# Cross attention, time mixing, causal and rotated attention, two mixture-of-experts layers

A Trainium2 kernel in raw Bass, and a series of changes to it. Each change is traced through the code, then its result is given.

The kernel keeps 1024 tokens in SBUF as eight tiles of 128 and carries them through cross attention, time mixing, a first expert layer, a decoder with causal and cross attention, an attention with learned rotations, and a second expert layer. The five engines run separate instruction streams, and named semaphores alone order them. Matrix products that need more precision are split into a rounded high part and a low remainder, and Pool computes many of the remainders. Before the rotated attention, Pool splits the `Whel`, `WqD` and `WkD` weights and fills `ones`, while the vector engine writes bias rows into `bias_at`, which is `ph[0]`, `ph[1]` and `pl[0]`, buffers that the first expert layer has released. The tensor engine's `rotate` adds each bias by a matmul against `ones`, then three products of high and low parts.

## The inputs

The reference program's inputs, by name, type and shape:

~~~text
x: float32 [32, 32, 128]
ctx_1024: float32 [32, 257, 128]
L0_attn_Wk: float32 [128, 128]
L0_attn_Wv: float32 [128, 128]
L0_attn_Wr: float32 [128, 128]
L0_attn_Wo: float32 [128, 128]
L0_attn_time_decay: float32 [128]
L0_attn_time_first: float32 [128]
L0_attn_time_mix_key: float32 [128]
L0_attn_time_mix_value: float32 [128]
L0_attn_time_mix_receptance: float32 [128]
L0_ffn_shared_up: float32 [512, 128]
L0_ffn_shared_gate: float32 [512, 128]
L0_ffn_shared_down: float32 [128, 512]
L0_ffn_routed_up: float32 [7, 512, 128]
L0_ffn_routed_gate: float32 [7, 512, 128]
L0_ffn_routed_down: float32 [7, 128, 512]
L0_ffn_router_w: float32 [7, 128]
L1_xattn_w1: float32 [128, 512]
L1_xattn_b1: float32 [512]
L1_xattn_w2: float32 [512, 128]
L1_xattn_b2: float32 [128]
L1_xattn_g1: float32 [128]
L1_xattn_beta1: float32 [128]
L1_xattn_g2: float32 [128]
L1_xattn_beta2: float32 [128]
L1_xattn_g3: float32 [128]
L1_xattn_beta3: float32 [128]
L1_attn_Wq: float32 [128, 128]
L1_attn_bq: float32 [128]
L1_attn_Wk: float32 [128, 128]
L1_attn_bk: float32 [128]
L1_attn_Wv: float32 [128, 128]
L1_attn_bv: float32 [128]
L1_attn_Wo: float32 [128, 128]
L1_attn_bo: float32 [128]
L1_attn_Whel: float32 [16, 64, 8]
L1_attn_bhel: float32 [16, 64]
L1_ffn_gate: float32 [128, 16]
L1_ffn_W1: float32 [16, 128, 256]
L1_ffn_b1: float32 [16, 256]
L1_ffn_W2: float32 [16, 256, 128]
L1_ffn_b2: float32 [16, 128]
~~~

## The kernel

This version passes the check below. Parts that the changes do not touch are left out, as marked.

~~~python
import math
from contextlib import ExitStack
import concourse.bass as bass
from concourse import mybir
F32 = mybir.dt.float32
F32R = mybir.dt.float32r
BF16 = mybir.dt.bfloat16
I32 = mybir.dt.int32
ALU = mybir.AluOpType
ACT = mybir.ActivationFunctionType
AX = mybir.AxisListType
P = 128
NSEQ, T, D = 32, 32, 128
NT = NSEQ * T // P
HT = NT // 2
HN = HT * P
SPT = P // T
SPH = SPT * HT
S = 257
EPS = 1e-5
NE0, FF0, TOP0 = 8, 512, 2
NE1, FF1, TOP1 = 16, 256, 3
FFD = 512
NH, HD, HP = 16, 8, 32
NEG = -1e38
LN2 = math.log(2.0)
QF = float(HD) ** 0.5 / HP
VECS = [("tmk", 1), ("tmv", 1), ("tmr", 1), ("td", 1), ("tf", 1), ("db1", FFD // P), ("bqE", 2), ("bkE", 2), ("bqD", 4), ("bkD", 4),
        ("b1m", NE1 * FF1 // P)]
MATS = [("Wk", D), ("Wv", D), ("Wr", D), ("Wo", D), ("router", NE0 - 1), ("dw1", FFD), ("dw2", FFD),
        ("WqE", D), ("WkE", D), ("WvT", D), ("WoT", D), ("Whel", NH // 2 * 2 * P), ("WqD", 4 * P), ("WkD", 4 * P),
        ("gate", NE1)]
ROWS = [("g1", D), ("be1", D), ("g2", D), ("be2", D), ("g3", D), ("be3", D), ("b2", D), ("bv", D), ("bo", D)]
CONSTS = [("ident", P), ("causal", P), ("seq4", SPT), ("slot4", SPT * HD), ("biaslo", 1), ("maskA", 1), ("maskB", 1),
          ("newseq", T), ("rev0", NE0 - 1), ("rev1", NE1), ("sel0", NE0 + 1), ("sel1", NE1)]
def offsets(table):
    at, out = 0, {}
    for name, width in table:
        out[name] = (at, width)
        at += width
    return out, at
VEC_AT, VEC_W = offsets(VECS)
MAT_AT, MAT_W = offsets(MATS)
ROW_AT, ROW_W = offsets(ROWS)
CON_AT, CON_W = offsets(CONSTS)
def build(nc, d):
    with ExitStack() as ctx:
        def sb(name, shape, dt=F32):
            return ctx.enter_context(nc.sbuf_tensor(name, shape, dt))
        def sem(name):
            return ctx.enter_context(nc.semaphore(name))
        turn = [ctx.enter_context(nc.psum_tensor(f"turn{k}", [P, 512], F32)) for k in range(2)]
        pair = [ctx.enter_context(nc.psum_tensor(f"pair{k}", [P, 2, 512], F32)) for k in range(3)]
# ... lines 54 to 63 left out
        X = sb("X", [P, NT, D])
        Y = sb("Y", [P, NT, D])
        Y2b = sb("Y2b", [P, NT * D + 8])
        Y2 = Y2b[:, 0:NT * D].rearrange("p (t h) -> p t h", t=NT)
        YT = sb("YT", [P, NT * P])
# ... lines 69 to 75 left out
        with nc.sbuf_tensor("arena", [P, NSEQ * (S + 2 * D)], F32) as arena:
# ... lines 77 to 95 left out
        def slot(k, n=1):
            return work[:, k * HN:(k + n) * HN]
        def vcol(name, k=0, n=1):
            return vec[:, VEC_AT[name][0] + k:VEC_AT[name][0] + k + n]
        def mcol(name, k=0, n=None):
            a, w = MAT_AT[name]
            return mat[:, a + k:a + k + (w if n is None else n)]
        def rcol(name):
            return row[:, ROW_AT[name][0]:ROW_AT[name][0] + D]
        def ccol(name):
            return con[:, CON_AT[name][0]:CON_AT[name][0] + CON_AT[name][1]]
        def half(buf, h):
            return buf[:, h * HT:(h + 1) * HT, :].rearrange("p t h -> p (t h)")
        def yt(h):
            return YT[:, h * HN:(h + 1) * HN]
        def blk(ap, i):
            return ap[:, i * P:(i + 1) * P]
        ident = ccol("ident")
        cprobs = lambda t: work[:, t * 260:t * 260 + S]
# ... lines 115 to 124 left out
        moe_copy = lambda h: slot(5 + h)
        g3f = work[0:3 * NE1, 7 * HN:9 * HN]
        sprob, spT, smask = (lambda h: slot(11 + h)), (lambda h: slot(13 + h)), (lambda h: slot(15 + h))
        hid = lambda h: slot(4 * h, 4)
        HEL = [(u // 4, u % 4) for u in range(8)]
        aslot = lambda k: arena[:, k * HN:(k + 1) * HN]
        rot = lambda n: aslot(n % 8)
        dot_q, dot_k = (lambda u: aslot(8 + u % 2)), (lambda u, k: aslot(10 + 2 * k + u % 2))
        rslot = lambda k: arena_r[:, k * HN:(k + 1) * HN]
        qe_h, qe_l = (lambda h, w: rslot(22 + 4 * h + 2 * w)), (lambda h, w: rslot(23 + 4 * h + 2 * w))
        sq = lambda m: slot(4 + 2 * (m % 2), 2)
        n2 = lambda m: slot(8 + m % 2)
        sx, ex, ets = (lambda u: slot(10 + u % 2)), (lambda u: slot(12 + u % 2)), (lambda u: slot(14 + u % 2))
        oT = lambda h: slot(16)
        hsum, hm = (lambda u: hstat[:, 16 * (u % 2):16 * (u % 2) + 16]), hstat[:, 32:48]
        vb_at = [Y2b[:, 0:HN], Y2b[:, HN:2 * HN], arena[:, 30 * HN:31 * HN], arena[:, 31 * HN:32 * HN],
                 wraw[:, 0:HN], wraw[:, HN:2 * HN], wraw[:, 2 * HN:3 * HN], slot(17)]
        vb = lambda t: vb_at[t]
        bias_at, ones = [ph[0], ph[1], pl[0]], pl[1]
        def hel_bias(k):
            r, c = (0, k) if k < 12 else (32, k - 12)
            return bias_at[c // 4][r:r + 2, (c % 4) * P:(c % 4 + 1) * P], ones[r:r + 2, :]
        def own_banks(rows):
            return pair[2][rows, :, :].rearrange("p j (i k t) -> p j i k t", i=2, k=2)[:, :, :, :, rows]
        def own_scores(u, p, rows):
            return sx(u)[rows, :].rearrange("p (i j k t) -> p j i k t", i=4, j=2, k=2)[:, :, 2 * p:2 * p + 2]
        def whel(parts, k):
            return parts[k // 12][:, (k % 12) * P:(k % 12 + 1) * P]
        def parts_of(w):
            return gpart[:, 0:NT * 3 * w].rearrange("p (t n) -> p t n", t=NT)
        x_loaded, con_loaded, par_loaded, zl_loaded = sem("x_loaded"), sem("con_loaded"), sem("par_loaded"), sem("zl_loaded")
        z_loaded = [sem(f"z_loaded{t}") for t in range(NT)]
        dve_step, act_step, pool_step = sem("dve_step"), sem("act_step"), sem("pool_step")
        const_ready = sem("const_ready")
        eps_ready, n_var, n_inv = sem("eps_ready"), sem("n_var"), sem("n_inv")
        tok_ready = sem("tok_ready")
        tr_done = sem("tr_done")
        feat_ready = sem("feat_ready")
        y_hi, y_lo = sem("y_hi"), sem("y_lo")
        c_scores, c_max, c_probs, c_last, c_ptr, c_pT, c_out, c_x = (
            sem("c_" + n) for n in ("scores", "max", "probs", "last", "ptr", "pT", "out", "x"))
        r_decay = sem("r_decay")
        r_ymix, r_mix, r_kvr, r_kv, r_er, r_max, r_arg, r_parg, r_exp, r_ev, r_rw, r_out = (
            sem("r_" + n) for n in ("ymix", "mix", "kvr", "kv", "er", "max", "arg", "parg", "exp", "ev", "rw", "out"))
        m_logits, m_shift, m_exp, m_parts, m_gT, m_g3 = (
            sem("m_" + n) for n in ("logits", "shift", "exp", "parts", "gT", "g3"))
        a_scores, a_masked, a_prob, a_out, a_y2 = (sem("a_" + n) for n in ("scores", "masked", "prob", "out", "y2"))
        f_h, f_relu, f_out, f_sum = (sem("f_" + n) for n in ("h", "relu", "out", "sum"))
        h_w, bias_loaded, h_bias = sem("h_w"), sem("bias_loaded"), sem("h_bias")
        h_e, h_eh, h_ec, h_hel, h_sq, h_n2, h_inv, h_norm, h_d, h_dq, h_dk, h_v, h_vb = (
            sem("h_" + n) for n in ("e", "eh", "ec", "hel", "sq", "n2", "inv", "norm", "d", "dq", "dk", "v", "vb"))
        h_s, h_sxa, h_sxd, h_sub, h_exp, h_sum, h_et, h_ets, h_pv, h_o, h_out, h_x = (
            sem("h_" + n) for n in ("s", "sxa", "sxd", "sub", "exp", "sum", "et", "ets", "pv", "o", "out", "x"))
        moe = [{n: sem(f"moe{k}_{n}") for n in (
            "wload", "whi", "wsplit", "gbc", "xcm", "xch", "xcp", "gate", "mm", "act", "mul", "hi", "prod", "down",
            "accdone", "copied", "back", "x")} for k in range(2)]
        stored = sem("stored")
        NF0, NF1 = FF0 // P, FF1 // P
        STEPS0 = [(k, h, f) for k in range(2) for h in range(2) for f in range(NF0)]
        STEPS1 = [(k, h, f) for k in range(4) for h in range(2) for f in range(NF1)]
        FREE0 = {"mul": 2, "prod": 4, "down": 2, "xcm": 2, "mm": 2 * NF0}
        FREE1 = {"mul": 2 * NF1, "prod": 4, "down": 4, "act": 4}
        WC = FF0
        WCH0, WCH1 = W0C // WC, W1C // WC
        ph4 = [b[:, 0:HN] for b in ph] + [b[:, W1C:W1C + HN] for b in wh]
        pl4 = [b[:, 0:HN] for b in pl] + [b[:, W1C:W1C + HN] for b in wl]
        def bodies(eng, n, body):
            with eng.Fori(0, n - 1) as i:
                body(i, False)
            body(n - 1, True)
        def own_wait(eng):
            eng.nop(nofuse=True)
        block = ctx.enter_context(nc.Block())
        @block.sync
        def _(sp):
# ... lines 200 to 210 left out
            for k, (w, cols, n) in enumerate(((d["w0"], W0C, NE0), (d["w1"], W1C, NE1 // 2))):
                m = moe[k]
                if k == 1:
                    sp.wait_ge(moe[0]["wsplit"], NE0 * WCH0)
                    sp.dma_start(wraw[0:34, :], d["hbias"]).then_inc(bias_loaded, 16)
                    sp.wait_ge(h_pv, len(HEL))
                sp.dma_start(wraw[:, 0:cols], w[0]).then_inc(m["wload"], 16)
# ... lines 218 to 222 left out
            for h in range(2):
                sp.wait_ge(moe[1]["x"], h + 1)
                sp.dma_start(ov[:, h * HT:(h + 1) * HT, :], X[:, h * HT:(h + 1) * HT, :]).then_inc(stored, 16)
            sp.wait_ge(stored, 32)
        @block.tensor
        def _(pe):
            turns = [0]
            def turn4(src):
# ... lines 231 to 235 left out
                for i in range(HT):
                    last = pe.transpose(blk(bank[n % 2], i), src(i), ident)
                last.then_inc(tr_done, 1)
                return n + 1
            def mm3(out, ah, al, bh, bl, start, stop):
                pe.matmul(out, ah, bh, start=start, stop=False)
                pe.matmul(out, ah, bl, start=False, stop=False)
                return pe.matmul(out, al, bh, start=False, stop=stop)
            def cross(call):
                def scores(t):
                    u = NT * call + t
                    pe.wait_ge(z_loaded[t], 32)
                    if u >= 2:
                        pe.wait_ge(c_last, u - 1)
                    for j in range(SPT):
                        b = SPT * t + j
                        last = pe.matmul(bank[2 + u % 2][T * j:T * j + T, 0:S], YT[:, b * T:(b + 1) * T], zT[:, b, :],
                                         start=True, stop=True)
                    last.then_inc(c_scores, 1)
                def turn_probs(t):
                    u = NT * call + t
                    pe.wait_ge(c_last, u + 1)
                    if u >= 2:
                        pe.wait_ge(c_pT, u - 1)
                    b = bank[4 + u % 2]
                    for c in range(2):
                        pe.transpose(blk(b, c), blk(cprobs(t), c), ident)
                    pe.transpose(b[0:SPT, 2 * P:3 * P], clast(t), ident).then_inc(c_ptr, 1)
                def weigh(t):
                    u = NT * call + t
                    pe.wait_ge(c_pT, u + 1)
                    if u >= 2:
                        pe.wait_ge(c_x, u - 1)
                    o = bank[6 + u % 2]
                    pe.matmul(o[:, 0:D], clastT(t), zlast[:, t, :], start=True, stop=False, skip_group_check=True)
                    for j in range(SPT):
                        for c in range(2):
                            last = pe.matmul(o[T * j:T * j + T, 0:D], cpT(t)[:, c * P + T * j:c * P + T * j + T],
                                             z[:, SPT * t + j, c, :], start=False, stop=c == 1, skip_group_check=True)
                    last.then_inc(c_out, 1)
                scores(0)
                scores(1)
                for t in range(NT + 1):
                    if t < NT:
                        turn_probs(t)
                    if t + 2 < NT:
                        scores(t + 2)
                    if t >= 1:
                        weigh(t - 1)
# ... lines 285 to 294 left out
            def close(acc, rows, m):
                for h in range(2):
                    last = pe.matmul(acc[h], zerob[0:rows, :], g3b[0:rows, h * HN:(h + 1) * HN], start=False, stop=True)
                last.then_inc(m["accdone"], 1)
            def turn_back(m):
                for h in range(2):
                    pe.wait_ge(m["copied"], h + 1)
                    for i in range(HT):
                        last = pe.transpose(blk(bank[2 + h], i), blk(moe_copy(h), i), ident)
                    last.then_inc(m["back"], 1)
            acc = [bank[6], bank[7]]
            def moe0():
                m = moe[0]
                ROWS = 3 * NE0
                def spread(expert, un, g):
# ... lines 310 to 312 left out
                    pe.matmul(bank[h], selb[0:ROWS, bass.ds(expert, 1)].to_broadcast([ROWS, P]),
                              g3b[0:ROWS, h * HN:(h + 1) * HN], start=True, stop=True).then_inc(m["gbc"], 1)
                def up(i, q, last=False):
                    k, h, f = STEPS0[q % len(STEPS0)]
                    expert = 2 * i + q // (2 * NF0)
# ... lines 318 to 345 left out
                def body(i, last):
                    for q in range(len(STEPS0)):
                        if not last or q + 2 < len(STEPS0):
                            up(i, q + 2, last)
                        down(i, q)
# ... lines 351 to 353 left out
            def moe1():
# ... lines 355 to 360 left out
                def up(i, q):
# ... lines 362 to 364 left out
                    if f == 0:
# ... lines 366 to 369 left out
                        pe.matmul(bank[h], selb[:, bass.ds(expert + (NE0 + 1), 1)].to_broadcast([3 * NE1, P]),
                                  g3b[:, cols], start=True, stop=True).then_inc(m["gbc"], 1)
                    pe.wait_ge(m["act"], base + q - 3 + FREE1["act"])
                    a = slice((k % 2) * 2 * FF1 + f * P, (k % 2) * 2 * FF1 + (f + 1) * P)
# ... lines 374 to 383 left out
                def body(i, last):
                    for q in range(len(STEPS1)):
                        if not last or q + 3 < len(STEPS1):
                            up(i, q + 3)
                        down(i, q)
# ... lines 389 to 398 left out
            for h in range(2):
# ... lines 400 to 402 left out
                for g, name in enumerate(("Wk", "Wv", "Wr")):
                    pe.wait_ge(r_mix, 3 * h + g + 1)
                    last = pe.matmul(bank[2 + 3 * h + g], mcol(name), rmix(h, g), start=True, stop=True)
                last.then_inc(r_kvr, 1)
            for h in range(2):
                pe.wait_ge(r_rw, h + 1)
                for i in range(HT):
                    last = pe.matmul(blk(bank[2 + h], i), blk(rw(h), i), mcol("Wo"), start=True, stop=True)
                last.then_inc(r_out, 1)
            for h in range(2):
# ... lines 413 to 416 left out
            for h in range(2):
                n = turn4(lambda i: Y[:, h * HT + i, :])
                pe.wait_ge(feat_ready, n)
                for i in range(HT):
                    y = blk(yt(h), i)
                    last = pe.matmul(blk(bank[2 + h], i), y, y, start=True, stop=True)
                last.then_inc(a_scores, 1)
            for h in range(2):
                n = turn4(lambda i: blk(sprob(h), i))
                pe.wait_ge(feat_ready, n)
                for i in range(HT):
                    last = pe.matmul(blk(bank[6 + h], i), blk(spT(h), i), Y[:, h * HT + i, :], start=True, stop=True)
                last.then_inc(a_out, 1)
            for h in range(2):
# ... lines 431 to 434 left out
            for h in range(2):
# ... lines 436 to 439 left out
                for f in range(FFD // P):
                    u = h * (FFD // P) + f
                    if u >= 2:
                        pe.wait_ge(f_relu, u - 1)
                    pe.matmul(bank[2 + u % 2], blk(mcol("dw1"), f), yt(h), start=True, stop=True).then_inc(f_h, 1)
                pe.wait_ge(f_relu, (h + 1) * (FFD // P))
                for i in range(HT):
                    for f in range(FFD // P):
                        last = pe.matmul(blk(bank[4 + h], i), blk(hid(h), f * HT + i), blk(mcol("dw2"), f),
                                         start=f == 0, stop=f == FFD // P - 1)
                last.then_inc(f_out, 1)
            def project(h):
                parity = yt(h).rearrange("p (m c) -> p c m", c=2)
                if h == 1:
                    pe.wait_ge(h_ec, 2)
                    pe.wait_ge(h_vb, HT)
                for w, name in enumerate(("WqE", "WkE")):
                    for g in range(2):
                        for c in range(2):
                            last = pe.matmul(bank[6 + w][64 * c:64 * c + 64, g * 256:(g + 1) * 256],
                                             mcol(name, g * 64, 64), parity[:, c, :], start=True, stop=True)
                    last.then_inc(h_e, 1)
            def dots(u, w):
# ... lines 463 to 471 left out
                    if u == 7:
                        pe.wait_ge(feat_ready, 17)
                else:
                    if u >= 3:
                        pe.wait_ge(h_o, u - 2)
                    if u == 7:
                        pe.wait_ge(h_x, 1)
                    if u == 1:
                        pe.wait_ge(feat_ready, 16)
                mm3(bank[w], blk(xch[w], g), blk(xcl[w], g), yTh[:, cols], yTl[:, cols], True, True).then_inc(h_d, 1)
            def rotate(u, w, j):
                h, g = HEL[u]
                n, pr = 4 * u + 2 * w + j, 2 * g + j
                if n == 3:
                    pe.wait_ge(f_sum, 2)
                if n >= 4:
                    pe.wait_ge(h_norm, n - 3)
                cols = slice((pr // 4) * 256, (pr // 4 + 1) * 256)
                for c in range(2):
                    bias, one = hel_bias(2 * pr + c)
                    o = bank[2 + n % 4][:, c * 256:(c + 1) * 256]
                    pe.matmul(o, bias, one[:, 0:256], start=True, stop=False)
                    last = mm3(o, whel(wh, 2 * pr + c), whel(wl, 2 * pr + c), qe_h(h, w)[:, cols], qe_l(h, w)[:, cols],
                               False, True)
                last.then_inc(h_hel, 1)
            def score(u, p):
                if p == 0:
                    pe.wait_ge(h_norm, 4 * u + 4)
                    pe.wait_ge(h_dq, u + 1)
                    pe.wait_ge(h_dk, u + 1)
                if 2 * u + p >= 1:
                    pe.wait_ge(h_sxa, 2 * u + p)
                    pe.wait_ge(h_sxd, 2 * u + p)
                for i in range(2):
                    cols = slice((2 * p + i) * P, (2 * p + i + 1) * P)
                    for k in range(2):
                        for n, (a, b) in enumerate(((rot(4 * u + k), rot(4 * u + 2 + k)), (dot_q(u), dot_k(u, k)))):
                            for j in range(2):
                                rows = slice(64 * j, 64 * j + 64)
                                last = pe.matmul(pair[2][:, j, (2 * i + k) * P:(2 * i + k + 1) * P], a[rows, cols],
                                                 b[rows, cols], start=n == 0, stop=n == 1, skip_group_check=True)
                last.then_inc(h_s, 1)
            def turn_weights(u):
# ... lines 515 to 520 left out
                for i in range(HT):
                    last = pe.transpose(blk(bank[0], i), blk(ex(u), i), ident)
                last.then_inc(h_et, 1)
            def weigh_values(u):
# ... lines 525 to 532 left out
                for i in range(HT):
                    last = pe.matmul(blk(bank[1], i), blk(ets(u), i), blk(vb(h * HT + i), g), start=True, stop=True)
                last.then_inc(h_pv, 1)
            def values(t, b):
                by_slot = mcol("WvT").rearrange("p (g s x) -> p s g x", g=4, s=4)
                for s in range(4):
                    for j in range(SPT):
                        c = (t * SPT + j) * T
                        last = pe.matmul(b[32 * s:32 * s + 32, 32 * j:32 * j + 32], YT[:, c:c + T], by_slot[:, s],
                                         start=True, stop=True)
                last.then_inc(h_v, 1)
            def turn_results(h):
                pe.wait_ge(h_ets, 4 * h + 4 + (h == 0))
                turn4(lambda i: Y[:, h * HT + i, :])
            def project_out(h):
                pe.wait_ge(h_o, 4 * h + 4 + (h == 0))
                pe.wait_ge(feat_ready, 17 + 2 * h)
                for i in range(HT):
                    last = pe.matmul(blk(bank[1], i), blk(oT(h), i), mcol("WoT"), start=True, stop=True)
                last.then_inc(h_out, 1)
            def prepare(h):
                if h == 1:
                    pe.wait_ge(h_dk, 1)
                n = turn4(lambda i: Y[:, h * HT + i, :])
                pe.wait_ge(feat_ready, n)
                project(h)
            prepare(0)
            pe.wait_ge(h_w, 1)
            pe.wait_ge(h_bias, 1)
            for u in range(len(HEL) + 2):
                if u % 4 == 0 and u < len(HEL):
                    pe.wait_ge(y_lo, 3 + u // 4)
                    pe.wait_ge(h_ec, 2 + u // 2)
                if u < len(HEL):
                    for w in range(2):
                        dots(u, w)
                    for w in range(2):
                        for j in range(2):
                            rotate(u, w, j)
                if u == 0:
                    for t in range(HT):
                        if t >= 2:
                            pe.wait_ge(h_vb, t - 1)
                        values(t, bank[6 + t % 2])
                    prepare(1)
                    pe.wait_ge(h_ec, 4)
                if u >= 2:
                    turn_weights(u - 2)
                if 1 <= u <= len(HEL):
                    score(u - 1, 0)
# ... lines 583 to 607 left out
        def _(act):
            count = {"turn": 0, "step": 0, "norm": 0}
            def step(ins):
                count["step"] += 1
                ins.then_inc(act_step, 1)
                act.wait_ge(act_step, count["step"])
            def copy_turned(dst):
                n = count["turn"]
                count["turn"] += 1
                act.wait_ge(tr_done, n + 1)
                act.activation(dst, bank[n % 2], ACT.Copy).then_inc(feat_ready, 1)
            def inverse_std(*halves):
                hs = slice(halves[0] * HT, (halves[-1] + 1) * HT)
                count["norm"] += 1
                act.wait_ge(n_var, count["norm"])
                step(act.activation(ry[:, hs], mv[:, hs, 1], ACT.Ln, bias=eps[:, :]))
                act.activation(ry[:, hs], ry[:, hs], ACT.Exp, scale=-0.5).then_inc(n_inv, 1)
            def round_turned(h):
                act.wait_ge(feat_ready, count["turn"])
                c = slice(h * HN, (h + 1) * HN)
                act.activation(yTh[:, c], YT[:, c], ACT.Copy).then_inc(y_hi, 1)
            scale = float(D) ** -0.5
            LN_EXP = "natural_log_exp_and_others"
# ... lines 631 to 695 left out
            bodies(act, NE0 // 2, body0)
            act.wait_ge(m["accdone"], 1)
            for h in range(2):
                act.activation(moe_copy(h), bank[6 + h], ACT.Copy).then_inc(m["copied"], 1)
# ... lines 700 to 720 left out
            for h in range(2):
                copy_turned(yt(h))
                for f in range(FFD // P):
                    u = h * (FFD // P) + f
                    act.wait_ge(f_h, u + 1)
                    act.activation(hid(h)[:, f * HN:(f + 1) * HN], bank[2 + u % 2], ACT.Relu,
                                   bias=vcol("db1", f)).then_inc(f_relu, 1)
            def squares(m):
                if m >= 2:
# ... lines 730 to 734 left out
            def inverse(m):
                act.wait_ge(h_n2, m + 1)
                step(act.activation(n2(m), n2(m), ACT.Ln, scale=float(2 ** 20), bias=lntiny[:, :]))
                act.activation(n2(m), n2(m), ACT.Exp, scale=-0.5, bias=(cq, ck)[m % 2][:, :]).then_inc(h_inv, 1)
            def extract(u, p):
                act.wait_ge(h_s, 2 * u + p + 1)
# ... lines 741 to 746 left out
            def prepare(h):
                copy_turned(yt(h))
                for w, name in enumerate(("bqE", "bkE")):
                    act.wait_ge(h_e, 2 * h + w + 1)
                    for g in range(2):
                        c = slice(g * 256, (g + 1) * 256)
                        last = act.activation(qe_h(h, w)[:, c], bank[6 + w][:, c], ACT.Identity, bias=vcol(name, g))
                    last.then_inc(h_eh, 1)
                round_turned(h)
# ... lines 756 to 760 left out
            for u in range(len(HEL) + 2):
                if u < len(HEL):
                    act.wait_ge(h_d, 2 * u + 1)
                    if u >= 2:
                        act.wait_ge(h_s, 2 * u - 2)
                    act.activation(dot_q(u), bank[0], ACT.Identity, bias=vcol("bqD", u % 4)).then_inc(h_dq, 1)
                if u >= 2:
                    act.wait_ge(h_sub, u - 1)
# ... lines 769 to 800 left out
            act.activation(gq[:, :, 0:NE1], gq[:, :, 0:NE1], ACT.Exp).then_inc(m_exp, 1)
            m = moe[1]
            act.sem_inc(m["act"], FREE1["act"])
            def relu(i, q):
                base = len(STEPS1) * i
                m = moe[1]
                act.wait_ge(m["mm"], base + q + 1)
                act.wait_ge(m["mul"], base + q - 1 + FREE1["mul"])
                own_wait(act)
                k, h, f = STEPS1[q % len(STEPS1)]
                at = 4 * NF1 * i + (VEC_AT["b1m"][0] + q // (2 * NF1) * NF1 + f)
                act.activation(act_out[q % 2], bank[2 + q % 4], ACT.Relu, bias=vec[:, bass.ds(at, 1)])\
                    .then_inc(m["act"], 1)
            def body1(i, last):
                m, base = moe[1], len(STEPS1) * i
                for q in range(len(STEPS1)):
                    act.wait_ge(m["mul"], base + q + 1 + FREE1["mul"])
# ... lines 818 to 823 left out
            bodies(act, NE1 // 4, body1)
            act.wait_ge(m["accdone"], 1)
            for h in range(2):
                act.activation(moe_copy(h), bank[6 + h], ACT.Copy).then_inc(m["copied"], 1)
        @block.gpsimd
        def _(pool):
# ... lines 830 to 836 left out
            pool.tensor_copy(selb[:, :], con[0:3 * NE1, CON_AT["sel0"][0]:CON_AT["sel1"][0] + CON_AT["sel1"][1]])\
                .then_inc(pool_step, 1)
            pool.wait_ge(pool_step, 1)
            pool.wait_ge(par_loaded, 4 * 16)
            pool.sem_inc(const_ready, 1)
# ... lines 842 to 849 left out
                pool.wait_ge(r_ev, 2 * h + 1)
                pool.tensor_tensor(rmix(h, 1), rexp(h, 3), rmix(h, 1), ALU.mult).then_inc(r_ev, 1)
            def y_rest(h, n):
                pool.wait_ge(y_hi, n)
                c = slice(h * HN, (h + 1) * HN)
                pool.tensor_tensor(yTl[:, c], YT[:, c], yTh[:, c].bitcast(F32), ALU.subtract).then_inc(y_lo, 1)
            def weights_lo(m, nch, load, k):
                for c in range(nch):
                    cols = slice(c * WC, (c + 1) * WC)
                    pool.wait_ge(m["whi"], nch * load + c + 1)
                    pool.tensor_tensor(wl[k][:, cols], wraw[:, cols], wh[k][:, cols].bitcast(F32), ALU.subtract)\
                        .then_inc(m["wsplit"], 1)
            def pool_body0(i, last):
                weights_lo(moe[0], WCH0, 2 * i + 1, 1)
                if not last:
                    weights_lo(moe[0], WCH0, 2 * i + 2, 0)
            for h in range(2):
                y_rest(h, h + 1)
            weights_lo(moe[0], WCH0, 0, 0)
            bodies(pool, NE0 // 2, pool_body0)
            pool.wait_ge(moe[0]["accdone"], 1)
            pool.memset(ones[0:34, :].bitcast(F32), 1.0)
            parts = [(wh[0][:, :], wl[0][:, :], mcol("Whel", 0, W0C)),
                     (wh[1][:, 0:HN], wl[1][:, 0:HN], mcol("Whel", W0C, HN)),
                     (xch[0][:, :], xcl[0][:, :], mcol("WqD")), (xch[1][:, :], xcl[1][:, :], mcol("WkD"))]
            for hi, lo, w in parts:
                pool.tensor_copy(hi, w).then_inc(pool_step, 1)
            pool.wait_ge(pool_step, 5)
            for hi, lo, w in parts:
                last = pool.tensor_tensor(lo, w, hi.bitcast(F32), ALU.subtract)
            last.then_inc(h_w, 1)
            def add_squares(m):
                pool.wait_ge(h_sq, 2 * m + 2)
                if m >= 2:
                    pool.wait_ge(h_norm, 2 * m - 2)
                s4 = sq(m).rearrange("p (j c m) -> p j c m", j=2, c=2)
                pool.tensor_tensor(n2(m).rearrange("p (j m) -> p j m", j=2), s4[:, :, 0], s4[:, :, 1], ALU.add)\
                    .then_inc(h_n2, 1)
            y_rest(0, 3)
            for m in range(2 * len(HEL)):
                add_squares(m)
                if m == 1:
                    y_rest(1, 4)
            def split_pair(load, k, free):
                m = moe[1]
                pool.wait_ge(m["wload"], 16 * load + 16)
                if free is not None:
                    pool.wait_ge(m["down"], free)
                for c in range(WCH1):
# ... lines 899 to 906 left out
            def pool_body1(i, last):
                split_pair(2 * i + 1, 1, 4 * NF1 * (2 * i) + FREE1["down"])
                if not last:
                    split_pair(2 * i + 2, 0, 4 * NF1 * (2 * i + 1) + FREE1["down"])
# ... lines 911 to 915 left out
        def _(dve):
            count = {"step": 0, "norm": 0}
            def step(ins):
                count["step"] += 1
                ins.then_inc(dve_step, 1)
                dve.wait_ge(dve_step, count["step"])
            def layernorm(halves, src, dst, after=None):
                ts = range(halves[0] * HT, (halves[-1] + 1) * HT)
                hs = slice(ts[0], ts[-1] + 1)
                for t in ts:
                    last = dve.bn_stats(st[:, t, :], src[:, t, :])
                step(last)
                for t in ts:
                    last = dve.bn_aggr(mv[:, t, :], st[:, t, :])
                count["norm"] += 1
                last.then_inc(n_var, 1)
                dve.wait_ge(n_var, count["norm"])
                v, r, w = ve[:, hs], ry[:, hs], rt[:, hs]
                step(dve.tensor_scalar(v, mv[:, hs, 1], EPS, None, ALU.add))
                dve.wait_ge(n_inv, count["norm"])
                step(dve.tensor_tensor(w, r, r, ALU.mult))
                step(dve.scalar_tensor_tensor(w, w, -0.5, v, ALU.mult, ALU.mult))
                step(dve.scalar_tensor_tensor(r, w, 1.5, r, ALU.add, ALU.mult))
                for h in halves:
                    for t in range(h * HT, (h + 1) * HT):
                        last = dve.tensor_scalar(dst[:, t, :], src[:, t, :], mv[:, t, 0:1], ry[:, t:t + 1],
                                                 ALU.subtract, ALU.mult)
                    if after is None:
                        last.then_inc(tok_ready, 1)
                    else:
                        step(last)
                        after(h)
            def along(name):
                return rcol(name).rearrange("p (a h) -> p a h", a=1).to_broadcast([P, HT, D])
            def affine(h, buf, g, b):
                v = buf[:, h * HT:(h + 1) * HT, :]
                step(dve.tensor_tensor(v, v, along(g), ALU.mult))
                return dve.tensor_tensor(v, v, along(b), ALU.add)
            def cross(call):
                def top(t):
                    dve.wait_ge(c_scores, NT * call + t + 1)
                    step(dve.tensor_reduce(nmx[:, t:t + 1], bank[2 + t % 2][:, 0:S], AX.X, ALU.max))
                    dve.tensor_scalar(nmx[:, t:t + 1], nmx[:, t:t + 1], -float(D) ** -0.5, None, ALU.mult)\
                        .then_inc(c_max, 1)
                def result(t):
                    dve.wait_ge(c_out, NT * call + t + 1)
                    o = bank[6 + t % 2]
                    if call == 0:
                        dve.tensor_tensor(X[:, t, :], o[:, 0:D], X[:, t, :], ALU.add).then_inc(c_x, 1)
                    else:
                        dve.scalar_tensor_tensor(Y2[:, t, :], o[:, 0:D], ssum[:, t:t + 1], Y2[:, t, :],
                                                 ALU.mult, ALU.add).then_inc(c_x, 1)
                if call == 1:
                    top(0)
                    top(1)
                for t in range(NT + 2):
                    if t < NT:
                        u = NT * call + t
                        dve.wait_ge(c_probs, u + 1)
                        dve.tensor_scalar(clast(t), ccol("seq4"), cprobs(t)[:, S - 1:S], None, ALU.mult)\
                            .then_inc(c_last, 1)
                        if call == 1:
                            step(dve.reciprocal(ssum[:, t:t + 1], ssum[:, t:t + 1]))
                        dve.wait_ge(c_ptr, u + 1)
                        b = bank[4 + u % 2]
                        dve.tensor_copy(clastT(t), b[0:SPT, 2 * P:3 * P])
                        dve.tensor_copy(cpT(t), b[:, 0:2 * P]).then_inc(c_pT, 1)
                    if t >= 2:
                        result(t - 2)
                    if call == 1 and t + 2 < NT:
                        top(t + 2)
                dve.wait_ge(c_x, (call + 1) * NT)
            def over_experts(v, ne):
                return v[:, :].rearrange("p (t a) -> p t a", a=1).to_broadcast([P, NT, ne])
# ... lines 990 to 1026 left out
            def moe_end(m):
                for h in range(2):
                    dve.wait_ge(m["back"], h + 1)
                    dve.tensor_tensor(half(X, h), bank[2 + h], half(X, h), ALU.add).then_inc(m["x"], 1)
# ... lines 1031 to 1052 left out
            for h in range(2):
                dve.wait_ge(r_kv, h + 1)
                K = rmix(h, 0)
# ... lines 1056 to 1094 left out
            routing_parts(NE0, 0)
            m = moe[0]
            dve.sem_inc(m["mul"], FREE0["mul"])
            dve.sem_inc(m["prod"], FREE0["prod"])
            dve.sem_inc(m["xcm"], FREE0["xcm"])
            def scale_input(un, g):
                dve.wait_ge(m["gbc"], g + 1)
                dve.tensor_tensor(xc, bank[un % 2], yt(un % 2), ALU.mult).then_inc(m["xcm"], 1)
            def input_lo(un, g):
                dve.wait_ge(m["xch"], g + 1)
                dve.tensor_tensor(xcl[un % 2][:, :], xc, xch[un % 2][:, :].bitcast(F32), ALU.subtract)\
                    .then_inc(m["xcp"], 1)
# ... lines 1107 to 1114 left out
            def next_input(i, q, last):
                f, un = q % NF0, q // NF0 + 1
                if last and un >= 4 or f > 1:
                    return
                if f == 0:
                    dve.wait_ge(m["xcp"], 4 * i + un)
# ... lines 1121 to 1132 left out
            gated(0, 0)
            next_input(0, 0, False)
            bodies(dve, NE0 // 2, body0)
            moe_end(m)
# ... lines 1137 to 1143 left out
                step(dve.tensor_tensor(s3, bank[2 + h].rearrange("p (t k) -> p t k", t=HT), causal, ALU.add))
                step(dve.tensor_reduce(nmx[:, hs], s3, AX.X, ALU.max))
                dve.tensor_scalar(nmx[:, hs], nmx[:, hs], -float(D) ** -0.5, None, ALU.mult).then_inc(a_masked, 1)
            for h in range(2):
                hs = slice(h * HT, (h + 1) * HT)
                dve.wait_ge(a_prob, h + 1)
                dve.sem_inc(tok_ready, 1)
                step(dve.reciprocal(ssum[:, hs], ssum[:, hs]))
            for h in range(2):
                dve.wait_ge(a_out, h + 1)
                for i in range(HT):
                    t = h * HT + i
                    last = dve.scalar_tensor_tensor(Y2[:, t, :], blk(bank[6 + h], i), ssum[:, t:t + 1], Y[:, t, :],
                                                    ALU.mult, ALU.add)
                last.then_inc(a_y2, 1)
            dve.wait_ge(a_y2, 2)
            layernorm((0, 1), Y2, Y2, lambda h: affine(h, Y2, "g1", "be1").then_inc(tok_ready, 1))
            dve.wait_ge(tok_ready, 12)
            cross(1)
            layernorm((0, 1), Y2, Y2, lambda h: affine(h, Y2, "g2", "be2").then_inc(tok_ready, 1))
            dve.wait_ge(bias_loaded, 16)
            dve.wait_ge(moe[0]["accdone"], 1)
            for c, b in enumerate(bias_at):
                raw = wraw[0:34, c * HN:(c + 1) * HN]
                step(dve.tensor_copy(b[0:34, :], raw))
                last = dve.scalar_tensor_tensor(b[0:34, :], b[0:34, :].bitcast(F32), ccol("biaslo")[0:34, :], raw,
                                                ALU.mult, ALU.add)
            last.then_inc(h_bias, 1)
            def finish_decoder(h):
                dve.wait_ge(tok_ready, 13 + h)
                dve.wait_ge(tr_done, 13 + h)
                v = Y2[:, h * HT:(h + 1) * HT, :]
                step(dve.tensor_tensor(v, v, along("b2"), ALU.add))
                dve.wait_ge(f_out, h + 1)
                dve.tensor_tensor(half(Y2, h), bank[4 + h], half(Y2, h), ALU.add).then_inc(f_sum, 1)
                dve.wait_ge(f_sum, h + 1)
                layernorm((h,), Y2, Y2, lambda h: step(affine(h, Y2, "g3", "be3")))
                step(dve.tensor_tensor(half(X, h), half(Y2, h), half(X, h), ALU.add))
                layernorm((h,), X, Y)
            def split_qk(h):
                for w, name in enumerate(("bqE", "bkE")):
                    dve.wait_ge(h_eh, 2 * h + w + 1)
                    for g in range(2):
# ... lines 1187 to 1193 left out
            def mask_dot(u):
                dve.wait_ge(h_d, 2 * u + 2)
                if u >= 2:
                    dve.wait_ge(h_s, 2 * u - 2)
                bias = vcol("bkD", u % 4)
                dve.tensor_scalar(dot_k(u, 0), bank[1], bias, ccol("maskA"), ALU.add, ALU.mult)
                dve.tensor_scalar(dot_k(u, 1), bank[1], bias, ccol("maskB"), ALU.add, ALU.mult).then_inc(h_dk, 1)
            def extract(u, p):
                dve.wait_ge(h_s, 2 * u + p + 1)
# ... lines 1203 to 1235 left out
            def softmax_sum(u):
                dve.wait_ge(h_exp, u + 1)
                r = hsum(u)
                step(dve.tensor_reduce(r, ex(u).rearrange("p (g t) -> p g t", t=T), AX.X, ALU.add))
                dve.reciprocal(r, r).then_inc(h_sum, 1)
# ... lines 1241 to 1257 left out
            def add_out(h):
                dve.wait_ge(h_out, h + 1)
                dve.tensor_tensor(half(X, h), bank[1], half(X, h), ALU.add).then_inc(h_x, 1)
            dve.wait_ge(h_bias, 1)
            for u in range(len(HEL) + 2):
                if u == 0:
# ... lines 1264 to 1319 left out
def kernel(**inputs):
# ... lines 1321 to 1325 left out
    def columns(v, n):
        return v.reshape(n, P).T
    def chunks(m):
        return m.reshape(-1, P, m.shape[1]).transpose(1, 0, 2).reshape(P, -1)
# ... lines 1330 to 1332 left out
    def strips(m):
        out = np.zeros((m.shape[1], 4, 4, T), f32)
        for g in range(4):
            for r, s in strip_of.items():
                out[:, g, s, 0:HD] = m[(4 * g + r) * HD:(4 * g + r + 1) * HD].T
        return out.reshape(m.shape[1], 4 * P)
# ... lines 1339 to 1353 left out
    def parity_bias(b):
        return np.concatenate([b.reshape(2, 64).T] * 2, 0)
# ... lines 1356 to 1385 left out
    def pack(table, parts):
        for name, width in table:
            assert parts[name].shape[1] == width, (name, parts[name].shape)
        return np.concatenate([np.asarray(parts[name], f32) for name, _ in table], 1)
# ... lines 1390 to 1408 left out
    args = {k: nc.dram_tensor(f"in_{k}", v.shape, F32, kind="ExternalInput").ap() for k, v in arrays.items()}
    args["out"] = nc.dram_tensor("out_x", (NT * P, D), F32, kind="ExternalOutput").ap()
# ... lines 1411 to 1414 left out
~~~

## The check

Each version is built for the chip and then run in the instruction-level simulator with its race detector on. The run must end, and the outputs must be finite and agree with the reference within bounds. A version can fail by a data race (a PSUM bank conflict among them), a semaphore race, a deadlock, NaN or inf, wrong values, a read of memory that it has not written, or a refusal by the build. The simulator fills memory that was never written with NaN and refuses most reads of bytes that still belong to an earlier tile.

## Change 1, to the kernel above

~~~diff
--- before.py
+++ after.py
@@ -143,7 +143,7 @@
         bias_at, ones = [ph[0], ph[1], pl[0]], pl[1]
         def hel_bias(k):
             r, c = (0, k) if k < 12 else (32, k - 12)
-            return bias_at[c // 4][r:r + 2, (c % 4) * P:(c % 4 + 1) * P], ones[r:r + 2, :]
+            return blk(bias_at[c // 4], c % 4), ones[:, 8 * r:8 * r + 256]
         def own_banks(rows):
             return pair[2][rows, :, :].rearrange("p j (i k t) -> p j i k t", i=2, k=2)[:, :, :, :, rows]
         def own_scores(u, p, rows):
@@ -170,7 +170,7 @@
             sem("m_" + n) for n in ("logits", "shift", "exp", "parts", "gT", "g3"))
         a_scores, a_masked, a_prob, a_out, a_y2 = (sem("a_" + n) for n in ("scores", "masked", "prob", "out", "y2"))
         f_h, f_relu, f_out, f_sum = (sem("f_" + n) for n in ("h", "relu", "out", "sum"))
-        h_w, bias_loaded, h_bias = sem("h_w"), sem("bias_loaded"), sem("h_bias")
+        h_w, bias_loaded, h_bias, bias_zero = sem("h_w"), sem("bias_loaded"), sem("h_bias"), sem("bias_zero")
         h_e, h_eh, h_ec, h_hel, h_sq, h_n2, h_inv, h_norm, h_d, h_dq, h_dk, h_v, h_vb = (
             sem("h_" + n) for n in ("e", "eh", "ec", "hel", "sq", "n2", "inv", "norm", "d", "dq", "dk", "v", "vb"))
         h_s, h_sxa, h_sxd, h_sub, h_exp, h_sum, h_et, h_ets, h_pv, h_o, h_out, h_x = (
@@ -490,7 +490,7 @@
                 for c in range(2):
                     bias, one = hel_bias(2 * pr + c)
                     o = bank[2 + n % 4][:, c * 256:(c + 1) * 256]
-                    pe.matmul(o, bias, one[:, 0:256], start=True, stop=False)
+                    pe.matmul(o, bias, one, start=True, stop=False)
                     last = mm3(o, whel(wh, 2 * pr + c), whel(wl, 2 * pr + c), qe_h(h, w)[:, cols], qe_l(h, w)[:, cols],
                                False, True)
                 last.then_inc(h_hel, 1)
@@ -868,13 +868,19 @@
             weights_lo(moe[0], WCH0, 0, 0)
             bodies(pool, NE0 // 2, pool_body0)
             pool.wait_ge(moe[0]["accdone"], 1)
-            pool.memset(ones[0:34, :].bitcast(F32), 1.0)
+            for b in bias_at:
+                pool.memset(b[:, :].bitcast(F32), 0.0)
+            pool.memset(ones[:, :].bitcast(F32), 0.0).then_inc(pool_step, 1)
+            pool.wait_ge(pool_step, 2)
+            for r in (0, 32):
+                pool.memset(ones[r:r + 2, 8 * r:8 * r + 256].bitcast(F32), 1.0).then_inc(bias_zero, 1)
+            pool.wait_ge(bias_zero, 2)
             parts = [(wh[0][:, :], wl[0][:, :], mcol("Whel", 0, W0C)),
                      (wh[1][:, 0:HN], wl[1][:, 0:HN], mcol("Whel", W0C, HN)),
                      (xch[0][:, :], xcl[0][:, :], mcol("WqD")), (xch[1][:, :], xcl[1][:, :], mcol("WkD"))]
             for hi, lo, w in parts:
                 pool.tensor_copy(hi, w).then_inc(pool_step, 1)
-            pool.wait_ge(pool_step, 5)
+            pool.wait_ge(pool_step, 6)
             for hi, lo, w in parts:
                 last = pool.tensor_tensor(lo, w, hi.bitcast(F32), ALU.subtract)
             last.then_inc(h_w, 1)
@@ -1162,7 +1168,7 @@
             cross(1)
             layernorm((0, 1), Y2, Y2, lambda h: affine(h, Y2, "g2", "be2").then_inc(tok_ready, 1))
             dve.wait_ge(bias_loaded, 16)
-            dve.wait_ge(moe[0]["accdone"], 1)
+            dve.wait_ge(bias_zero, 1)
             for c, b in enumerate(bias_at):
                 raw = wraw[0:34, c * HN:(c + 1) * HN]
                 step(dve.tensor_copy(b[0:34, :], raw))
~~~

The change makes `hel_bias` return operands over all partitions, zero-fills `bias_at` and `ones` on the Pool engine, sets two windows of `ones` to 1.0, and adds the semaphore `bias_zero`. Two things are to be checked: whether every row outside the chosen pair contributes exactly zero to the matmul in `rotate`, and whether the zero fills of `bias_at` finish before the vector engine writes rows 0:34.

Pool sets all of `ones` to 0.0, then rows 0:2 in columns 0:256 and rows 32:34 in columns 256:512 to 1.0. `hel_bias` returns columns 0:256 for `r = 0` and 256:512 for `r = 32`, so each window holds 1.0 in its own two rows and 0.0 in the other 126. The bias rows facing those zeros are written memory: the zero fill in 34:128, the loaded `hbias` in 0:34. Their products are zero.

`pool_step` is 1 after the `selb` copy; the full memset of `ones`, issued behind the three fills of `bias_at`, makes it 2. The Trainium skill's "GPSIMD Engine Reference" says that a core starts an instruction after finishing its share of the one before, and that completion needs all eight cores, so `pool.wait_ge(pool_step, 2)` covers the fills. Both increments of `bias_zero` come after it, and with them the vector engine's writes. Four copies then bring `pool_step` to 6, the new threshold, and `h_w` follows `pool.wait_ge(bias_zero, 2)`.

Verdict: it passes the check.

Result: the version passed the check.

## Change 2, on top of change 1

~~~diff
--- before.py
+++ after.py
@@ -1168,7 +1168,7 @@
             cross(1)
             layernorm((0, 1), Y2, Y2, lambda h: affine(h, Y2, "g2", "be2").then_inc(tok_ready, 1))
             dve.wait_ge(bias_loaded, 16)
-            dve.wait_ge(bias_zero, 1)
+            dve.wait_ge(moe[0]["accdone"], 1)
             for c, b in enumerate(bias_at):
                 raw = wraw[0:34, c * HN:(c + 1) * HN]
                 step(dve.tensor_copy(b[0:34, :], raw))
~~~

The change makes the vector engine wait on `moe[0]["accdone"]` instead of `bias_zero` before it writes the bias rows into `bias_at`. Two things are to be checked: whether the vector engine's writes to rows 0:34 of `bias_at` are ordered after the Pool engine's zero memsets of those buffers, and whether `h_bias` and `h_w` together cover everything `rotate` reads through `hel_bias`.

The vector engine's `step(dve.tensor_copy(b[0:34, :], raw))` writes rows 0:34 of `ph[0]`, `ph[1]` and `pl[0]`. Pool's `pool.memset(b[:, :].bitcast(F32), 0.0)` writes all 128 rows of the same three buffers. Pool issues those memsets behind `pool.wait_ge(moe[0]["accdone"], 1)`, and the vector engine now waits for the same semaphore at the same value. `close` raises it once, and that lets both engines go. The other wait, `bias_loaded`, follows `sp.wait_ge(moe[0]["wsplit"], NE0 * WCH0)`, which counts Pool's subtractions in `weights_lo`, all issued before the memsets. Neither wait covers a memset.

`h_w` stands behind Pool's memsets and `h_bias` behind the vector engine's writes, so `rotate` reads after both. That orders the reader against the writers, not the two writers against each other.

Two engines thus write rows 0:34 of `ph[0]`, the first buffer of `bias_at`, with no semaphore between them. If the memset lands second, the biases become zeros.

Verdict: it fails with a data race.

Result: the version failed with a data race.

~~~text
RaceCondition: Single-core race (core 0)
WRITE(ph0) without proper synchronization with prior op WRITE(ph0) which is Pool instruction #45, but this WRITE is only synchronized with Pool instructions through #44.
Prior Instruction I-3850 :  PL Memset wait:S[moe0_accdone]>=1 out=[dt.float32@ph0_set:[[512, 128], [1, 512]]] mode=Const constant=0 
Current Instruction I-4892 : DVE TensorCopy wait:S[moe0_accdone]>=1 out=[dt.float32r@ph0_set:[[512, 34], [1, 512]]] in=[dt.float32@wraw_set:[[1536, 34], [1, 512]]]  update:S[dve_step]++1
~~~

## Change 3, on top of change 1

~~~diff
--- before.py
+++ after.py
@@ -880,7 +880,7 @@
                      (xch[0][:, :], xcl[0][:, :], mcol("WqD")), (xch[1][:, :], xcl[1][:, :], mcol("WkD"))]
             for hi, lo, w in parts:
                 pool.tensor_copy(hi, w).then_inc(pool_step, 1)
-            pool.wait_ge(pool_step, 6)
+            pool.wait_ge(pool_step, 5)
             for hi, lo, w in parts:
                 last = pool.tensor_tensor(lo, w, hi.bitcast(F32), ALU.subtract)
             last.then_inc(h_w, 1)
@@ -1168,7 +1168,7 @@
             cross(1)
             layernorm((0, 1), Y2, Y2, lambda h: affine(h, Y2, "g2", "be2").then_inc(tok_ready, 1))
             dve.wait_ge(bias_loaded, 16)
-            dve.wait_ge(bias_zero, 1)
+            dve.wait_ge(bias_zero, 2)
             for c, b in enumerate(bias_at):
                 raw = wraw[0:34, c * HN:(c + 1) * HN]
                 step(dve.tensor_copy(b[0:34, :], raw))
~~~

The change lowers the Pool engine's wait on `pool_step` after the copies of `parts` from 6 to 5, and raises the vector engine's wait on `bias_zero` from 1 to 2. Two things are to be checked: whether `bias_zero` reaches 2 without depending on the vector engine's later work, and whether every `hi` copy, `xch[1]` included, has completed before its subtraction reads it.

`bias_zero` is raised by the two 1.0 memsets of `ones`, and Pool itself waits there for 2. Ahead of them Pool waits for `accdone`, which the tensor engine raises when the first expert layer closes, and for its own `pool_step`. Neither needs anything that the vector engine does after its wait, so 2 is reached.

`pool_step` takes 1 from the `selb` copy and 1 from the full memset of `ones`. The copies into `wh[0]`, `wh[1]`, `xch[0]` and `xch[1]` make it 3, 4, 5 and 6. A wait for 5 is met when the copy into `xch[0]` completes. The fourth subtraction reads `xch[1]`, whose copy carries the sixth increment, and no wait between that write and that read asks for it. The race detector refuses it.

The Trainium skill's "GPSIMD Engine Reference" describes a stale read where a different core wrote the partitions. Here each core reads back its own 16, a case that the page neither names as stale nor declares safe; the check asks for the wait all the same.

Verdict: it fails with a data race.

Result: the version failed with a data race.

~~~text
RaceCondition: Single-core race (core 0)
READ(xch1) without proper synchronization with prior op WRITE(xch1) which is Pool instruction #54, but this READ is only synchronized with Pool instructions through #53.
Prior Instruction I-3861 :  PL TensorCopy out=[dt.float32r@xch1_set:[[512, 128], [1, 512]]] in=[dt.float32@mat_set+4615:[[5143, 128], [1, 512]]]  update:S[pool_step]++1
Current Instruction I-3866 :  PL TensorTensor out=[dt.float32r@xcl1_set:[[512, 128], [1, 512]]] in=[dt.float32@mat_set+4615:[[5143, 128], [1, 512]], dt.float32@xch1_set:[[512, 128], [1, 512]]] op=AluOpType.subtract  update:S[h_w]++1
~~~

## Change 4, on top of change 1

~~~diff
--- before.py
+++ after.py
@@ -490,7 +490,7 @@
                 for c in range(2):
                     bias, one = hel_bias(2 * pr + c)
                     o = bank[2 + n % 4][:, c * 256:(c + 1) * 256]
-                    pe.matmul(o, bias, one, start=True, stop=False)
+                    pe.matmul(o, bias, one[:, 0:256], start=True, stop=False)
                     last = mm3(o, whel(wh, 2 * pr + c), whel(wl, 2 * pr + c), qe_h(h, w)[:, cols], qe_l(h, w)[:, cols],
                                False, True)
                 last.then_inc(h_hel, 1)
@@ -1168,7 +1168,7 @@
             cross(1)
             layernorm((0, 1), Y2, Y2, lambda h: affine(h, Y2, "g2", "be2").then_inc(tok_ready, 1))
             dve.wait_ge(bias_loaded, 16)
-            dve.wait_ge(bias_zero, 1)
+            dve.wait_ge(bias_zero, 2)
             for c, b in enumerate(bias_at):
                 raw = wraw[0:34, c * HN:(c + 1) * HN]
                 step(dve.tensor_copy(b[0:34, :], raw))
~~~

The change slices `one` to columns 0:256 in the bias matmul of `rotate`, and raises the vector engine's wait on `bias_zero` from 1 to 2. Two things are to be checked: whether the sliced operand selects the same columns of `ones` that `hel_bias` returns for both values of `r`, and whether `bias_zero` receives two increments that do not depend on the waiting vector engine.

`hel_bias` returns `ones[:, 8 * r:8 * r + 256]`: columns 0:256 for `r = 0`, columns 256:512 for `r = 32`. Either operand is 256 columns wide before `rotate` receives it. The slice `one[:, 0:256]` counts from the operand's own first column, so it takes all 256, and the window for `r = 32` still begins at column 256 of `ones`, where rows 32:34 hold 1.0. The matmul gets the same operand.

`bias_zero` is raised once in each pass of `for r in (0, 32)`, 1 + 1 = 2, the new threshold. Ahead of those passes Pool waits for `accdone` and for `pool_step` at 2, made of the `selb` copy and the full memset of `ones`. The tensor engine raises `accdone` at the close of the first expert layer, and the vector engine's share of that layer, `bodies(dve, NE0 // 2, body0)`, stands before this wait in its program. No circle forms. Both 1.0 memsets are issued after the wait that covers the zero fills, so rows 0:34 of `bias_at` are written over finished zeros.

Verdict: it passes the check.

Result: the version passed the check.
